# A change to a kernel

A Trainium2 kernel in raw Bass. Each change is traced through the code before it is run; then its result is given, and at the end why.

## The inputs

From the reference program:

~~~python
kernel_name = 'mk_vit_tower_postln_d4_tok_img1024_r4_c03c64'
~~~

The reference program's inputs, by name, type and shape:

~~~text
x: float32 [32, 3, 128, 128]
L0_tok_W: float32 [256, 768]
L0_tok_b: float32 [256]
L0_attn_qkv_w: float32 [768, 256]
L0_attn_q_norm_w: float32 [16]
L0_attn_q_norm_b: float32 [16]
L0_attn_k_norm_w: float32 [16]
L0_attn_k_norm_b: float32 [16]
L0_attn_proj_w: float32 [256, 256]
L0_attn_proj_b: float32 [256]
L0_ffn_norm_scale: float32 [256]
L0_ffn_w_router: float32 [8, 256]
L0_ffn_w_up: float32 [8, 1408, 256]
L0_ffn_w_down: float32 [8, 256, 704]
L1_attn_Wq: float32 [256, 256]
L1_attn_Wk: float32 [256, 256]
L1_attn_Wv: float32 [256, 256]
L1_attn_Wo: float32 [256, 256]
L1_attn_Wbet: float32 [256, 16]
L1_attn_Wf: float32 [256, 16]
L1_attn_norm_w: float32 [256]
L1_ffn_W_r: float32 [256, 256]
L1_ffn_W_k: float32 [256, 256]
L1_ffn_W_v: float32 [256, 256]
L1_ffn_mu_r: float32 [256]
L1_ffn_mu_k: float32 [256]
L2_attn_w_qkv: float32 [768, 256]
L2_attn_w_out: float32 [256, 256]
L2_ffn_controller: float32 [256, 16, 4]
L2_ffn_f1: float32 [256, 16, 4, 64]
L2_ffn_f2: float32 [16, 4, 64, 256]
L2_ffn_bias: float32 [16, 4, 64]
L3_attn_W: float32 [256, 256]
L3_attn_b: float32 [256]
L3_ffn_weight_int8: int8 [256, 256]
L3_ffn_weight_scale: float32 [256, 1]
L3_ffn_bias: float32 [256]
~~~

## The kernel

This version passes the check below. Parts that the changes do not touch are left out, as marked.

~~~python
from contextlib import ExitStack
import concourse.bass as bass
from concourse import mybir
ALU = mybir.AluOpType
ACT = mybir.ActivationFunctionType
AX = mybir.AxisListType
F32 = mybir.dt.float32
BF16 = mybir.dt.bfloat16
I32 = mybir.dt.int32
U32 = mybir.dt.uint32
I8 = mybir.dt.int8
P = 128
# ... lines 13 to 26 left out
E = 8
HID = 704
HIDC = -(-HID // P)
HLAST = HID - (HIDC - 1) * P
SLOTS = 40
USED = 2 * T + E - 1
# ... lines 33 to 38 left out
class Tally:
    def __init__(self, eng, sem, turn=0, per=0):
        self.eng, self.sem, self.base, self.n = eng, sem, turn * per, 0
    def mark(self, ins):
        ins.then_inc(self.sem, 1)
        self.n += 1
# ... lines 45 to 48 left out
def bcast(ap, axis, n):
    ap = ap.unsqueeze(axis)
    shape = [int(s) for s in ap.shape]
    shape[axis] = n
    return ap.to_broadcast(shape)
# ... lines 54 to 66 left out
def keep_warm(pe, out, ident, times):
    for _ in range(times):
        pe.matmul(out, ident, ident, start=True, stop=True, skip_group_check=True)
def transposes(pe, out, src, ident, chunks):
    for c in range(chunks):
        ins = pe.transpose(out[:, c, :], src[:, c * P:(c + 1) * P], ident)
# ... lines 73 to 119 left out
def attention_act(act, sem, turn, p, s, B, stage, scale):
# ... lines 121 to 129 left out
    if stage in ("exp_a", "exp_b"):
# ... lines 131 to 133 left out
        for k in range(2):
            r = 2 * half + k
            ins = act.activation(pt[:, r, :, :], B[r].rearrange("p (c n) -> p c n", c=HC), ACT.Exp, scale=scale)
# ... lines 137 to 143 left out
def attention_dve(dve, sem, turn, p, s, B, tally, stage):
# ... lines 145 to 154 left out
    if stage == "divide":
        dve.wait_ge(sem("o_made"), v)
        o = heads(B[1])
        tally.mark(dve.reciprocal(s["den"], o[:, :, HD]))
        tally.settle()
        dve.tensor_tensor(s["o"].rearrange("p (h x) -> p h x", h=HEADS), o[:, :, 0:HD], bcast(s["den"], 2, HD),
# ... lines 161 to 179 left out
        ins = pe.transpose(out[:, c * P:(c + 1) * P], probs[:, c * P:(c + 1) * P], ident)
# ... lines 181 to 205 left out
def vit_tower(nc, io, out):
    ctx = ExitStack()
    with ctx:
        def sb(name, shape, dt=F32, where=ctx):
            return where.enter_context(nc.sbuf_tensor(name, shape, dt))
        banks = ctx.enter_context(nc.psum_tensor("banks", [P, 8, 512], F32))
        H = sb("H", [P, T, D])
        ident = sb("ident", [P, P])
# ... lines 214 to 216 left out
        const_in = ctx.enter_context(nc.semaphore("routing_in"))
        xn_rows = nc.dram_tensor("xn_rows", (T * P, D), F32).ap()
        token_rows = nc.dram_tensor("token_rows", ((2 * T + USED) * P, D), F32).ap()
# ... lines 220 to 224 left out
        const = routing_constants(nc, ctx)
# ... lines 226 to 228 left out
        def fetch_constants(sp):
            for name in const:
                sp.dma_start(const[name][:], io[name]).then_inc(const_in, 16)
        embed_and_first_attention(nc, io, banks, H, ident, minus_half, loaded, scores_all, top, which, xn_rows, fetch_constants,
                                  first_constants)
        vit_rest(nc, io, banks, H, ident, ident_bf, minus_half, const, const_in, scores_all, top, which, gate, xn_rows,
# ... lines 235 to 238 left out
def embed_and_first_attention(nc, io, banks, H, ident, minus_half, loaded, scores_all, top, which, xn_rows, fetch_constants, first_constants):
    with ExitStack() as ctx:
        def sb(name, shape, dt=F32):
            return ctx.enter_context(nc.sbuf_tensor(name, shape, dt))
        sem = Sems(nc, ctx, "a")
# ... lines 244 to 307 left out
        with nc.Block() as block:
# ... lines 309 to 353 left out
            def _(pe):
# ... lines 355 to 445 left out
                def warm(bank, times):
                    def step(t):
                        keep_warm(pe, banks[:, bank, 0:P], ident[:, :], times.get(t, 0))
# ... lines 449 to 456 left out
            def _(act):
# ... lines 458 to 470 left out
                def exponent(t):
                    act.wait_ge(sem("shifted"), t + 1)
                    act.activation(probs[:, :], probs[:, :], ACT.Exp, scale=HD ** -0.5).then_inc(sem("probs"), 1)
                def head_guess(t):
# ... lines 475 to 477 left out
                    act.activation(log_var[:, :], hs[:, :], ACT.Ln, bias=head_eps[:, :], scale=1.0 / HD
                                   ).then_inc(sem("head_log"), 1)
                    act.wait_ge(sem("head_log"), t + 1)
                    act.activation(guess[:, :], log_var[:, :], ACT.Exp, scale=-0.5).then_inc(sem("head_guess"), 1)
# ... lines 482 to 498 left out
                def copy_qk(t):
                    act.wait_ge(sem("qkT_made"), t + 1)
                    act.activation(QT[:, :, :], halves(QKT[:, 0:D]), ACT.Identity, bias=head_w[:, 1:2],
                                   scale=head_w[:, 0:1]).then_inc(sem("qT_copied"), 1)
                    for e in range(2):
                        ins = act.activation(KT[:, :, :, e, :].rearrange("p c i k -> p (c i) k"),
                                             QKT[:, D:2 * D].rearrange("p (c k) -> p c k", k=TOK), ACT.Identity,
                                             bias=k_cols[:, 1, e:e + 1], scale=k_cols[:, 0, e:e + 1])
                    ins.then_inc(sem("kT_copied"), 1)
                def rms(t):
# ... lines 509 to 511 left out
                    act.activation(sq2[:, :], H[:, t, :], ACT.Square, accum_out=ss[:, :]).then_inc(sem("rms_sum"), 1)
# ... lines 513 to 518 left out
            def _(dve):
# ... lines 520 to 532 left out
                def shift(t):
# ... lines 534 to 539 left out
                    dve.tensor_tensor(by_head_key(probs[:, :]), scores_view(S), bcast(by_head(neg[:, :]), 3, TOK),
# ... lines 541 to 551 left out
                def normed(t):
                    dve.wait_ge(sem("ln_rstd"), t + 1)
                    dve.tensor_scalar(H[:, t, :], r[:, :], agg[:, 0:1], agg[:, 1:2], ALU.subtract, ALU.mult
                                      ).then_inc(sem("ln_done"), 1)
                def scale_heads(t):
                    dve.wait_ge(sem("head_guess"), t + 1)
                    dve.tensor_tensor(newton[:, :], guess[:, :], guess[:, :], ALU.mult).then_inc(sem("newton_a"), 1)
                    dve.wait_ge(sem("newton_a"), t + 1)
                    dve.wait_ge(sem("head_var"), t + 1)
                    dve.scalar_tensor_tensor(out=newton[:, :], in0=newton[:, :], scalar=-0.5, in1=head_var[:, :],
                                             op0=ALU.mult, op1=ALU.mult).then_inc(sem("newton_b"), 1)
                    dve.wait_ge(sem("newton_b"), t + 1)
                    dve.scalar_tensor_tensor(out=rstd[:, :], in0=newton[:, :], scalar=1.5, in1=guess[:, :],
                                             op0=ALU.add, op1=ALU.mult).then_inc(sem("head_rstd"), 1)
                    dve.wait_ge(sem("head_rstd"), t + 1)
                    if t:
                        dve.wait_ge(sem("qkT_made"), t)
                    dve.tensor_tensor(per_head(qk[:, :]), per_head(QK), bcast(rstd[:, :], 2, HD), ALU.mult
                                      ).then_inc(sem("qk_scaled"), 1)
                def copy_PT(t):
                    dve.wait_ge(sem("PT_made"), t + 1)
                    dve.tensor_copy(PT[:, 4:8, :].rearrange("p c n -> p (c n)"), PTB[:, 4 * P:8 * P]
                                    ).then_inc(sem("PT_high"), 1)
                def rms(t):
                    dve.wait_ge(sem("rms_sum"), t + 1)
                    dve.tensor_scalar(ss[:, :], ss[:, :], 1.0 / D, 1e-6, ALU.mult, ALU.add).then_inc(sem("rms_ready"), 1)
                def divide(t):
                    dve.wait_ge(sem("o_made"), t + 1)
                    dve.reciprocal(den[:, :], out_view(O)[:, :, HD]).then_inc(sem("den"), 1)
                    dve.wait_ge(sem("den"), t + 1)
                    if t:
                        dve.wait_ge(sem("oT_made"), t)
                    dve.tensor_tensor(per_head(o[:, :]), out_view(O)[:, :, 0:HD], bcast(den[:, :], 2, HD), ALU.mult
                                      ).then_inc(sem("o_divided"), 1)
                def scaled(t):
                    dve.wait_ge(sem("rms_rstd"), t + 1)
                    dve.scalar_tensor_tensor(out=xn_all[:, t, :], in0=H[:, t, :], scalar=ss[:, :], in1=rms_w[:, :],
                                             op0=ALU.mult, op1=ALU.mult).then_inc(sem("xn_made"), 1)
                def keep_scores(lo, hi):
                    dve.wait_ge(sem("routed"), hi)
                    dve.tensor_copy(scores_all[:, lo:hi, :].rearrange("p t e -> p (t e)"), ROUTED[:, lo * E:hi * E]
                                    ).then_inc(sem("scores_kept"), 1)
                    dve.wait_ge(sem("scores_kept"), 1 if hi < T else 2)
                    for t in range(lo, hi):
                        ins = dve.max(top[:, t, :], scores_all[:, t, :])
                    ins.then_inc(sem("tops"), 1)
                    dve.wait_ge(sem("tops"), 1 if hi < T else 2)
                    for t in range(lo, hi):
                        ins = dve.max_index(which[:, t, :], top[:, t, :], scores_all[:, t, :])
                    ins.then_inc(sem("choices"), 1)
                def first_scores(t):
                    if t == T - 1:
                        keep_scores(0, T - 2)
                dve.memset(minus_half[:, :], -0.5).then_inc(sem("half_set"), 1)
                dve.memset(head_eps[:, :], 1e-5).then_inc(sem("eps_set"), 1)
                for b in VB:
                    dve.memset(b[:], 0.0).then_inc(sem("VB_zero"), 1)
                dve.wait_ge(sem("VB_zero"), 2)
                for i, b in enumerate(VB):
                    for e in range(2):
                        ins = dve.memset(b[e * TOK:(e + 1) * TOK, :, :, e, HD], 1.0)
                ins.then_inc(sem("VB_cleared"), 1)
                dve.wait_ge(sem("second_weights"), 16 * len(second))
                heads = w_qkv[:, :, 0:2 * D].rearrange("p c (h x) -> p c h x", x=HD)
                dve.tensor_reduce(w_mean[:, :, :], heads, AX.X, ALU.add).then_inc(sem("w_sums"), 1)
                dve.wait_ge(sem("w_sums"), 1)
                dve.tensor_scalar(w_mean[:, :, :], w_mean[:, :, :], 1.0 / HD, None, ALU.mult).then_inc(sem("w_means"), 1)
                dve.wait_ge(sem("w_means"), 1)
                for c in range(DC):
                    ins = dve.tensor_tensor(heads[:, c, :, :], heads[:, c, :, :], bcast(w_mean[:, c, :], 2, HD),
                                            ALU.subtract)
                ins.then_inc(sem("weights_centred"), 1)
                dve.tensor_scalar(k_cols[:, 0, :], parity[:, :], head_w[:, 2:3], None, ALU.mult)
                dve.wait_ge(sem("k_bias_made"), 1)
                dve.tensor_scalar(k_cols[:, 1, :], parity[:, :], QKT[:, 0:1], None, ALU.mult).then_inc(sem("k_cols"), 1)
                dve.wait_ge(sem("first_weights"), 16 * len(first))
                dve.wait_ge(sem("third_weights"), 16 * len(third))
                ticks([(0, embedded), (2, add), (1, shift), (0, head_sums), (2, normed), (0, scale_heads), (1, copy_PT),
                       (2, rms), (1, divide), (1, first_scores), (2, scaled)])
                keep_scores(T - 2, T)
DEEP = 3
ROWS = 4
# ... lines 634 to 639 stand in the diff
    def sb(name, shape, dt=F32):
        return ctx.enter_context(nc.sbuf_tensor(name, shape, dt))
    return {"ramp": sb("ramp", [P, E]), "before": sb("before", [P, P], BF16), "ones": sb("ones", [P, P], BF16),
            "keep": sb("keep", [P, E * T]), "keep_e": sb("keep_e", [P, E]), "full": sb("full", [P, T]),
            "tile_no": sb("tile_no", [P, SLOTS]), "row_no": sb("row_no", [P, P]),
            "slot_start": sb("slot_start", [P, USED]), "pair_start": sb("pair_start", [P, PAIRS]),
            "lane": sb("lane", [P, 1]), "dump": sb("dump", [P, USED])}
def expert_layer(nc, ctx, sem, io, banks, ident, const, const_in, scores_all, top, which, gate, xn_rows, token_rows,
                 early_loads):
    def sb(name, shape, dt=F32):
        return ctx.enter_context(nc.sbuf_tensor(name, shape, dt))
    w_up = [sb(f"w_up{p}", [P, DC, 2 * HID]) for p in range(DEEP)]
    w_down = [sb(f"w_down{p}", [P, HIDC, D]) for p in range(DEEP)]
    rows = [sb(f"rows{p}", [P, D]) for p in range(ROWS)]
    rowsT = [sb(f"rowsT{p}", [P, DC, P]) for p in range(2)]
    silu = [sb(f"silu{p}", [P, HIDC, P]) for p in range(2)]
    hT = [sb(f"hT{p}", [P, HIDC, P]) for p in range(2)]
    res = [sb(f"res{p}", [P, D]) for p in range(KEPT)]
    which_f = sb("which_f", [P, T, 2])
    hot = sb("hot", [P, 2, T, E])
    both = sb("both", [P, T, E], BF16)
    shifted = sb("shifted", [P, T, E])
    total = sb("total", [P, T])
    tiles_before = sb("tiles_before", [P, E, T])
    per_tile = sb("per_tile", [P, E, T])
    cmp = sb("cmp", [P, E, T])
    need, ends, first = (sb(n, [P, E]) for n in ("need", "ends", "first"))
    where = sb("where", [P, T, E])
    picked = sb("picked", [P, 2, T, E])
    slot = sb("slot", [P, PAIRS])
    slot_at = sb("slot_at", [P, PAIRS])
    row = sb("row", [P, PAIRS])
    past = sb("past", [P, SLOTS, E])
    tile_f = sb("tile_f", [P, SLOTS])
    tile_at = sb("tile_at", [P, SLOTS], I32)
    row_hot = sb("row_hot", [P, PAIRS, P], BF16)
# ... lines 676 to 681 stand in the diff
    NAMES = banks[:, 6, 0:USED]
    UP = [banks[:, 3 * p:3 * p + 3, :].rearrange("p b n -> p (b n)")[:, 0:2 * HID] for p in range(2)]
    Y = banks[:, 6, 0:D]
    XT = banks[:, 7, 0:D]
    FULL = HIDC - 1
    def sync(sp):
        sp.wait_ge(sem("tile_at"), 1)
        for j in range(USED):
            p = j % DEEP
            e = sp.value_load(tile_at[0:1, j:j + 1], min_val=0, max_val=E - 1)
            if j == 1:
                sp.wait_ge(sem("rows0"), 16)
            if j >= DEEP:
                sp.wait_ge(sem("up_made"), j - DEEP + 1)
            sp.dma_start(w_up[p][:, :, :], io["up_w"][:, bass.ds(e, 1), :, :].rearrange("p e c n -> p (e c) n")
                         ).then_inc(sem(f"up_in{p}"), 16)
            if j == 8:
                early_loads(sp)
    def gpsimd(pool):
        def fetch_down(j):
            p = j % DEEP
            e = pool.value_load(tile_at[0:1, j:j + 1], min_val=0, max_val=E - 1)
            if j >= DEEP:
                pool.wait_ge(sem("y_made"), j - DEEP + 1)
            pool.dma_start(w_down[p][:, :, :],
                           io["down_w"][:, bass.ds(e, 1), :, :].rearrange("p e c n -> p (e c) n")
                           ).then_inc(sem(f"down_in{p}"), 16)
        def gather(j):
            if j >= ROWS:
                pool.wait_ge(sem("rowsT_made"), j - ROWS + 1)
            pool.indirect_dma_start(
                out=rows[j % ROWS][:, :], out_offset=None, in_=xn_rows,
                in_offset=bass.IndirectOffsetOnAxis(ap=source[:, j:j + 1].bitcast(U32), axis=0)
            ).then_inc(sem(f"rows{j % ROWS}"), 16)
        def send(j):
            pool.wait_ge(sem("y_copied"), j + 1)
            pool.indirect_dma_start(
                out=token_rows, out_offset=bass.IndirectOffsetOnAxis(ap=target[:, j:j + 1].bitcast(U32), axis=0),
# ... lines 720 to 726 stand in the diff
        gather(1)
        fetch_down(1)
        gather(2)
# ... lines 730 to 739 stand in the diff
    def all_sent(eng):
        for p in range(KEPT):
            eng.wait_ge(sem(f"sent{p}"), 16 * len(range(p, USED, KEPT)))
    def tensor(pe):
        def turn_rows(j):
            pe.wait_ge(sem(f"rows{j % ROWS}"), 16 * (j // ROWS) + 16)
            if j:
                pe.wait_ge(sem("rowsT_copied"), j)
            transposes(pe, XT.rearrange("p (c n) -> p c n", c=DC), rows[j % ROWS], ident[:, :], DC
                       ).then_inc(sem("rowsT_made"), 1)
        def up(j):
            w, x, out = w_up[j % DEEP], rowsT[j % 2], UP[j % 2]
            pe.wait_ge(sem(f"up_in{j % DEEP}"), 16 * (j // DEEP) + 16)
            pe.wait_ge(sem("rowsT_copied"), j + 1)
            if j >= 2:
                pe.wait_ge(sem("h_made"), j - 1)
            for m in range(2 * FULL + 1):
                for c in range(DC):
                    ins = pe.matmul(out[:, m * P:(m + 1) * P], w[:, c, m * P:(m + 1) * P], x[:, c, :],
                                    start=(c == 0), stop=(c == 1))
                if m == 3:
                    ins.then_inc(sem("gate_made"), 1)
                if m == 7:
                    ins.then_inc(sem("tail_made"), 1)
            ins.then_inc(sem("up_made"), 1)
        def down(j):
            pe.wait_ge(sem(f"down_in{j % DEEP}"), 16 * (j // DEEP) + 16)
            pe.wait_ge(sem("h_made"), j + 1)
            if j:
                pe.wait_ge(sem("y_copied"), j)
            for c in range(HIDC):
                ins = pe.matmul(Y, hT[j % 2][:, c, :], w_down[j % DEEP][:, c, :], start=(c == 0), stop=(c == FULL))
            ins.then_inc(sem("y_made"), 1)
        pe.wait_ge(const_in, 16 * len(const))
        pe.wait_ge(sem("both_hot"), 1)
        m = both[:, :, :].rearrange("p t e -> p (t e)")
        pe.matmul(rank_bank, const["before"][:, :], m, start=True, stop=True)
        pe.matmul(total_bank, const["ones"][:, :], m, start=True, stop=True).then_inc(sem("ranks"), 1)
# ... lines 778 to 789 stand in the diff
        pe.wait_ge(sem("h_padded"), 2)
        for j in range(USED):
            if j + 2 < USED:
                turn_rows(j + 2)
            if j + 1 < USED:
                up(j + 1)
            down(j)
    def scalar(act):
        def copy_rows(j):
            act.wait_ge(sem("rowsT_made"), j + 1)
            if j >= 2:
                act.wait_ge(sem("up_made"), j - 1)
            act.copy(rowsT[j % 2][:, :, :].rearrange("p c n -> p (c n)"), XT).then_inc(sem("rowsT_copied"), 1)
        def gate_values(j):
            out, s = UP[j % 2], silu[j % 2]
            act.wait_ge(sem("gate_made"), j + 1)
            if j >= 2:
                act.wait_ge(sem("h_made"), j - 1)
            act.activation(s[:, 0:4, :].rearrange("p c n -> p (c n)"), out[:, 0:4 * P], ACT.Silu)
            act.wait_ge(sem("tail_made"), j + 1)
            act.activation(s[:, 4, :], out[:, 4 * P:5 * P], ACT.Silu)
            act.activation(s[0:HLAST, 5, :], out[HLAST:P, 5 * P:6 * P], ACT.Silu).then_inc(sem("silu"), 1)
        act.wait_ge(sem("scores_shifted"), 1)
        act.activation(shifted[:, :, :], shifted[:, :, :], ACT.Exp).then_inc(sem("scores_exp"), 1)
# ... lines 814 to 822 stand in the diff
        gate_values(0)
        for j in range(USED):
            if j + 2 < USED:
                copy_rows(j + 2)
            if j + 1 < USED:
                gate_values(j + 1)
    def choose_slots(dve, tally):
        tally.mark(dve.tensor_copy(which_f[:, :, :], which[:, :, 0:2]))
        tally.settle()
        dve.wait_ge(const_in, 16 * len(const))
        for k in range(2):
            tally.mark(dve.tensor_tensor(hot[:, k, :, :], bcast(const["ramp"][:, :], 1, T), bcast(which_f[:, :, k], 2, E),
                                         ALU.is_equal))
        tally.settle()
        dve.tensor_tensor(both[:, :, :], hot[:, 0, :, :], hot[:, 1, :, :], ALU.add).then_inc(sem("both_hot"), 1)
        dve.tensor_tensor(shifted[:, :, :], scores_all[:, :, :], bcast(top[:, :, 0], 2, E), ALU.subtract
                          ).then_inc(sem("scores_shifted"), 1)
        dve.tensor_tensor(gate[:, 1, :], top[:, :, 1], top[:, :, 0], ALU.subtract).then_inc(sem("tops_shifted"), 1)
        dve.wait_ge(sem("ranks"), 1)
        tally.mark(dve.tensor_copy(per_tile[:, :, :], total_bank.rearrange("p (t e) -> p e t", e=E)))
        tally.settle()
        tally.mark(dve.tensor_tensor_scan(tiles_before[:, :, :].rearrange("p e t -> p (e t)"), const["keep"][:, :],
                                          per_tile[:, :, :].rearrange("p e t -> p (e t)"), 0.0, ALU.mult, ALU.add))
        tally.settle()
        tally.mark(dve.tensor_tensor(cmp[:, :, :], bcast(tiles_before[:, :, T - 1], 2, T),
                                     bcast(const["full"][:, :], 1, E), ALU.is_gt))
        tally.settle()
        tally.mark(dve.tensor_reduce(need[:, :], cmp[:, :, :], AX.X, ALU.add))
        tally.mark(dve.tensor_tensor(tiles_before[:, :, :], tiles_before[:, :, :], per_tile[:, :, :], ALU.subtract))
        tally.settle()
        tally.mark(dve.tensor_tensor_scan(ends[:, :], const["keep_e"][:, :], need[:, :], 0.0, ALU.mult, ALU.add))
        tally.settle()
        tally.mark(dve.tensor_tensor(first[:, :], ends[:, :], need[:, :], ALU.subtract))
        tally.mark(dve.tensor_tensor(where[:, :, :], rank_bank.rearrange("p (t e) -> p t e", e=E),
                                     tiles_before[:, :, :].rearrange("p e t -> p t e"), ALU.add))
        tally.settle()
        tally.mark(dve.tensor_scalar(first[:, :], first[:, :], float(P), -MIDDLE, ALU.mult, ALU.add))
        tally.settle()
        tally.mark(dve.tensor_tensor(where[:, :, :], where[:, :, :], bcast(first[:, :], 1, T), ALU.add))
        tally.settle()
        for k in range(2):
            tally.mark(dve.tensor_tensor(picked[:, k, :, :], hot[:, k, :, :], where[:, :, :], ALU.mult))
        tally.settle()
        tally.mark(dve.tensor_reduce(slot[:, :].rearrange("p (k t) -> p k t", k=2), picked[:, :, :, :], AX.X, ALU.add))
        tally.settle()
    def choose_experts(dve, tally):
        tally.mark(dve.tensor_tensor(past[:, :, :], bcast(const["tile_no"][:, :], 2, E), bcast(ends[:, :], 1, SLOTS),
                                     ALU.is_ge))
        tally.settle()
# ... lines 872 to 889 stand in the diff
        dve.wait_ge(sem("names"), 1)
        tally.mark(dve.tensor_scalar(source[:, :], NAMES, float(T * P - 1), None, ALU.add))
        tally.settle()
        dve.tensor_scalar(source[:, :], source[:, :], T * P - 1, None, ALU.bitwise_and).then_inc(sem("source"), 1)
        tally.mark(dve.tensor_scalar(empty[:, :], NAMES, 0.0, None, ALU.is_equal))
        tally.settle()
        tally.mark(dve.tensor_tensor(empty[:, :], empty[:, :], const["dump"][:, :], ALU.mult))
        tally.settle()
        dve.scalar_tensor_tensor(out=target[:, :], in0=NAMES, scalar=-1.0, in1=empty[:, :], op0=ALU.add, op1=ALU.add
                                 ).then_inc(sem("target"), 1)
    def weigh_choices(dve, tally):
        dve.wait_ge(sem("scores_exp"), 1)
        dve.wait_ge(sem("tops_exp"), 1)
        tally.mark(dve.tensor_reduce(total[:, :], shifted[:, :, :], AX.X, ALU.add))
        tally.settle()
        tally.mark(dve.tensor_scalar(total[:, :], total[:, :], 2.0, None, ALU.mult))
        tally.settle()
        tally.mark(dve.reciprocal(gate[:, 0, :], total[:, :]))
        tally.settle()
        tally.mark(dve.tensor_tensor(gate[:, 1, :], gate[:, 1, :], gate[:, 0, :], ALU.mult))
        tally.settle()
    def vector(dve):
        def hidden(j):
            out, s, h = UP[j % 2], silu[j % 2], hT[j % 2]
            dve.wait_ge(sem("silu"), j + 1)
            if j >= 2:
                dve.wait_ge(sem("y_made"), j - 1)
            dve.tensor_tensor(h[0:HLAST, 5, :], out[0:HLAST, 5 * P:6 * P], s[0:HLAST, 5, :], ALU.mult)
            dve.tensor_tensor(h[:, 4, :], out[:, 6 * P:7 * P], s[:, 4, :], ALU.mult)
            dve.wait_ge(sem("up_made"), j + 1)
            dve.tensor_tensor(h[:, 0:4, :].rearrange("p c n -> p (c n)"), out[:, 7 * P:11 * P],
                              s[:, 0:4, :].rearrange("p c n -> p (c n)"), ALU.mult).then_inc(sem("h_made"), 1)
        def result(j):
            dve.wait_ge(sem("y_made"), j + 1)
            if j >= KEPT:
                dve.wait_ge(sem(f"sent{j % KEPT}"), 16 * (j // KEPT))
            dve.tensor_copy(res[j % KEPT][:, :], Y).then_inc(sem("y_copied"), 1)
        tally = Tally(dve, sem("dve_route"))
        choose_slots(dve, tally)
        name_rows(dve, tally)
        weigh_choices(dve, tally)
        hidden(0)
        for j in range(USED):
            if j + 1 < USED:
                hidden(j + 1)
            result(j)
    return {"sync": sync, "gpsimd": gpsimd, "tensor": tensor, "scalar": scalar, "vector": vector, "all_sent": all_sent}
EARLY = 3
def vit_rest(nc, io, banks, H, ident, ident_bf, minus_half, const, const_in, scores_all, top, which, gate, xn_rows,
             token_rows, spare):
    chains = {n: nc.dram_tensor(f"chains_{n}", (CG, P, HD * TOK), F32).ap() for n in "qkvo"}
    rates = nc.dram_tensor("rates", (CG, IMAGES // CG, HEADS, 2, TOK), F32).ap()
    inter = nc.dram_tensor("inter", (T * GPT, ME, D), F32).ap()
    with ExitStack() as ctx:
        def sb(name, shape, dt=F32):
            return ctx.enter_context(nc.sbuf_tensor(name, shape, dt))
        sem = Sems(nc, ctx, "f")
        for name in ([f"stored_o{g}" for g in range(CG)] + [f"o_in{p}" for p in range(SLOTS_IN)]
                     + [f"in{g}" for g in range(4)] + ["middle_weights", "cleared", "w_o_scaled"]):
            sem(name)
        arena = sb("arena", [P, ARENA])
        weights = middle_weights(arena)
        res_x = [sb(f"res_x{p}", [P, 4, D]) for p in range(3)]
        keep = middle_buffers(res_x)
        VB, x1T, oTc = keep
        w_o, o_norm = weights["delta_o_w"], weights["delta_norm_w"]
        def fetch_weights(sp):
            for name in weights:
                sp.dma_start(weights[name], io[name]).then_inc(sem("middle_weights"), 16)
        def load_o(sp, t):
            load_chains(sp, chains["o"], oTc, t, sem(f"o_in{t % SLOTS_IN}"))
        def first_load(i):
            def load(queue):
                queue.wait_ge(sem("stored_o0"), 16)
                load_image(queue, chains["o"], oTc, 0, i, sem("o_in0"))
            return load
        def clear(pool):
            for b in VB:
                pool.memset(b[:], 0.0).then_inc(sem("cleared"), 1)
            pool.memset(x1T[:, :, :, 0], 0.0).then_inc(sem("cleared"), 1)
# ... lines 970 to 980 left out
        with ExitStack() as work:
# ... lines 982 to 984 left out
            with ExitStack() as buffers:
                experts = expert_layer(nc, buffers, work_sem, io, banks, ident, const, const_in, scores_all, top, which, gate,
# ... lines 987 to 1041 left out
def delta_front_buffers(nc, ctx):
    def sb(name, shape, dt=F32):
        return ctx.enter_context(nc.sbuf_tensor(name, shape, dt))
# ... lines 1045 to 1050 left out
def delta_chain_buffers(nc, ctx):
    def sb(name, shape, dt=F32):
        return ctx.enter_context(nc.sbuf_tensor(name, shape, dt))
# ... lines 1054 to 1060 left out
def delta_layer(nc, sem, io, banks, H, ident, minus_half, token_rows, gate, chains, rates, front, chain, all_sent,
# ... lines 1062 to 1175 left out
    def tensor(pe):
# ... lines 1177 to 1243 left out
        keep_warm(pe, banks[:, 7, 0:P], ident[:, :], 42)
# ... lines 1245 to 1298 left out
        keep_warm(pe, banks[:, 4, 0:P], ident[:, :], 44)
    def scalar(act):
        def norm(t):
            act.wait_ge(sem("ln_shift"), t + 1)
            act.activation(H[:, t, :], H[:, t, :], ACT.Identity, bias=shift[:, t:t + 1],
                           scale=agg[:, t, 1:2]).then_inc(sem("ln_done"), 1)
# ... lines 1305 to 1327 left out
        def rates_of(g):
# ... lines 1329 to 1331 left out
            act.activation(rate_made[:, :], rate_bank(), ACT.Tanh, scale=0.5).then_inc(sem("rate_made"), 1)
# ... lines 1333 to 1340 left out
        def scaled_values(t, dst):
            for g in range(CG):
                ins = act.activation(dst[:, g, :], v[:, g, :, t], ACT.Copy, scale=rn[:, g, t:t + 1])
# ... lines 1344 to 1349 left out
        def fade(t, h):
# ... lines 1351 to 1354 left out
            for g in (2 * h, 2 * h + 1):
                ins = act.activation(S[t % 2][:, g, :, :].rearrange("p v k -> p (v k)"),
                                     S[(t + 1) % 2][:, g, :, :].rearrange("p v k -> p (v k)"), ACT.Copy,
                                     scale=rate[:, g, 1, t:t + 1])
# ... lines 1359 to 1368 left out
        def mean_out():
            act.wait_ge(sem("o_summed"), 1)
            act.activation(n2[:, :, summed_early], o_n2(), ACT.Identity, scale=1.0 / HD, bias=small[:, 0:1]
                           ).then_inc(sem("on_mean"), 1)
        def guess(at, n):
            act.activation(rn[:, :, at], n2[:, :, at], ACT.Ln).then_inc(sem("on_log"), 1)
            act.wait_ge(sem("on_log"), n)
            act.activation(rn[:, :, at], rn[:, :, at], ACT.Exp, scale=-0.5).then_inc(sem("on_guess"), 1)
# ... lines 1377 to 1478 left out
    def vector(dve):
# ... lines 1480 to 1494 left out
        def newton(x, y, z):
            once.mark(dve.tensor_tensor(z, y, y, ALU.mult))
            once.settle()
            once.mark(dve.scalar_tensor_tensor(out=z, in0=z, scalar=-0.5, in1=x, op0=ALU.mult, op1=ALU.mult))
            once.settle()
            once.mark(dve.scalar_tensor_tensor(out=y, in0=z, scalar=1.5, in1=y, op0=ALU.add, op1=ALU.mult))
            once.settle()
        def sum_keys(g):
# ... lines 1503 to 1506 left out
            once.mark(dve.tensor_scalar(n2[:, g, :], n2[:, g, :], 1e-12, None, ALU.add))
            once.settle()
            x, y = n2[:, g, :].bitcast(I32), rn[:, g, :].bitcast(I32)
            once.mark(dve.tensor_scalar(y, x, 1, None, ALU.logical_shift_right))
            once.settle()
            once.mark(dve.tensor_scalar(y, y, -1.0, float(0x5F3759DF), ALU.mult, ALU.add))
# ... lines 1513 to 1515 left out
        def scale_keys(g):
            dve.wait_ge(sem(f"rates{g}"), 16)
            once.mark(dve.tensor_scalar(rate[:, g, 1, :], rate[:, g, 1, :], 0.5, 0.5, ALU.mult, ALU.add))
            by_rate = f[:, 0, g % 2, :]
            once.settle()
            once.mark(dve.scalar_tensor_tensor(out=by_rate, in0=rn[:, g, :], scalar=-1.0, in1=rate[:, g, 1, :],
# ... lines 1522 to 1526 left out
            once.mark(dve.tensor_tensor(link[:, g, :], by_rate, rn[:, g, :], ALU.mult))
            once.settle()
            once.mark(dve.tensor_tensor(by_rate[:, 1:], link[:, g, 1:], rate[:, g, 1, 0:TOK - 1], ALU.mult))
            once.settle()
        def make_ka(g, a, b):
            once.mark(dve.tensor_tensor(ka[:, a:b, g, :].rearrange("p t d -> p d t"), k[:, g, :, a:b],
                                        bcast(f[:, 0, g % 2, a:b], 1, HD), ALU.mult))
# ... lines 1534 to 1541 left out
        def read_keys(t):
            if t >= 3:
                dve.wait_ge(sem("u_made"), t - 2)
            for h in range(2):
                dve.wait_ge(sem(f"state{h}"), t - 1)
                dve.tensor_tensor(prod[t % 2][:, halves[h], :, 0:HD], S[t % 2][:, halves[h], :, :],
                                  bcast(ka[:, t, halves[h], :], 2, HD), ALU.mult).then_inc(sem(f"prod_made{h}"), 1)
        def read_queries(j):
# ... lines 1550 to 1553 left out
            dve.tensor_tensor(products[:, n % 2, 0:DIRECT * HD, :, j % 2].rearrange("p (g v) k -> p g v k", g=DIRECT),
                              S[j % 2][:, 0:DIRECT, :, :], bcast(qt[:, j, 0:DIRECT, :], 2, HD), ALU.mult
                              ).then_inc(sem("q_made"), 1)
        def read_last(j):
# ... lines 1558 to 1560 left out
            once.mark(dve.tensor_tensor(prod[j % 2][:, :, :, 0:HD], S[j % 2], bcast(qt[:, j, :, :], 2, HD), ALU.mult))
# ... lines 1562 to 1584 left out
        for n, (a, b) in enumerate(LASTS):
            dve.wait_ge(sem("last_squared"), n + 1)
            once.mark(dve.tensor_reduce(n2[:, :, a:b], last_squares[n].rearrange("p g d t -> p g t d"), AX.X, ALU.add))
# ... lines 1588 to 1593 left out
        for g in range(CG):
            dve.tensor_tensor(o[:, g, :, :], o[:, g, :, :], bcast(rn[:, g, :], 1, HD), ALU.mult
                              ).then_inc(sem(f"normed_o{g}"), 1)
    def gpsimd(pool):
# ... lines 1598 to 1610 left out
        def read_copy(j):
# ... lines 1612 to 1615 left out
            pool.tensor_tensor(products[:, n % 2, DIRECT * HD:CG * HD, :, j % 2], Sc[j % 2],
                               bcast(qt[:, j, DIRECT, :], 1, HD), ALU.mult).then_inc(sem("q_copy_made"), 1)
# ... lines 1618 to 1632 left out
        def correct(t):
            pool.tensor_tensor(prod[t % 2][:, :, :, HD], u[(t + 1) % 2], bcast(link[:, :, t], 2, HD), ALU.mult
                               ).then_inc(sem("corrected"), 1)
        def make_outer(t):
            pool.tensor_tensor(outer[t % 2], bcast(kt[:, t, :, :], 2, HD), bcast(u[t % 2], 3, HD), ALU.mult
# ... lines 1638 to 1696 left out
def middle_layers(nc, io, banks, H, ident, ident_bf, minus_half, keep, perm_t, sel, weights, next_o, o_in, fetch_more):
    with ExitStack() as ctx:
        def sb(name, shape, dt=F32):
            return ctx.enter_context(nc.sbuf_tensor(name, shape, dt))
        sem = Sems(nc, ctx, "b")
# ... lines 1702 to 1753 left out
        with nc.Block() as block:
# ... lines 1755 to 1762 left out
            def _(pool):
                def difference(t):
# ... lines 1765 to 1769 left out
                    pool.tensor_tensor(diff[:, :, :, :].rearrange("p c i t -> p (c i) t"), now, old, ALU.subtract
# ... lines 1771 to 1784 left out
            def _(pe):
# ... lines 1786 to 1887 left out
                def warm(bank, times):
                    def step(t):
                        keep_warm(pe, banks[:, bank, 0:P], ident[:, :], times.get(t, 0))
                    return step
                end = T - 1
                keep_warm(pe, banks[:, 0, 0:P], ident[:, :], 3)
# ... lines 1894 to 1898 left out
            def _(act):
# ... lines 1900 to 1910 left out
                def gates(t):
# ... lines 1912 to 1915 left out
                    act.activation(kr[:, :, :], halves(K), ACT.Relu).then_inc(sem("k_relu"), 1)
                    act.activation(gate[:, :], R, ACT.Tanh, scale=0.5).then_inc(sem("r_gate"), 1)
# ... lines 1918 to 1922 left out
                def exponent(t):
                    act.wait_ge(sem("shifted"), t + 1)
                    act.activation(probs[:, :], probs[:, :], ACT.Exp, scale=HD ** -0.5).then_inc(sem("probs"), 1)
# ... lines 1926 to 1937 left out
                def copy_qk(t):
# ... lines 1939 to 1942 left out
                    for e in range(2):
                        ins = act.activation(KT[:, :, :, e, :].rearrange("p c i k -> p (c i) k"),
                                             QKT[:, D:2 * D].rearrange("p (c k) -> p c k", k=TOK), ACT.Copy,
                                             scale=parity[:, e:e + 1])
# ... lines 1947 to 1965 left out
            def _(dve):
# ... lines 1967 to 1974 left out
                def normed(n, dst, r, t):
                    dve.wait_ge(sem(f"ln{n}_rstd"), t + 1)
                    dve.tensor_scalar(dst, r[:, :], agg[n][:, 0:1], agg[n][:, 1:2], ALU.subtract, ALU.mult
# ... lines 1978 to 1992 left out
                def shift(t):
# ... lines 1994 to 1999 left out
                    dve.tensor_tensor(by_head_key(probs[:, :]), scores_view(S), bcast(by_head(neg[:, :]), 3, TOK),
# ... lines 2001 to 2009 left out
                def permutation(t):
# ... lines 2011 to 2016 left out
                    dve.tensor_tensor(perm_t[:, t, :].rearrange("p (g t) -> p g t", t=GROUP),
                                      logits[:, :].rearrange("p (g t) -> p g t", t=GROUP),
                                      bcast(best[:, :], 2, GROUP), ALU.is_equal).then_inc(sem("perm"), 1)
# ... lines 2020 to 2036 left out
                def divide(t):
# ... lines 2038 to 2042 left out
                    dve.tensor_tensor(per_head(o[:, :]), out_view(O)[:, :, 0:HD], bcast(den[:, :], 2, HD), ALU.mult
                                      ).then_inc(sem("o_divided"), 1)
                def spread_perm(t):
# ... lines 2046 to 2048 left out
                    dve.tensor_tensor(spread[t % 2][:, :, :], bcast(PERM[:, 0:ME], 1, 4), bcast(in_quad[:, :], 2, ME),
# ... lines 2050 to 2057 left out
def last_layers(nc, io, banks, H, ident, ident_bf, minus_half, sel, perm_t, f1, f2, f_in, inter, res, spare):
    with ExitStack() as ctx:
        def sb(name, shape, dt=F32):
            return ctx.enter_context(nc.sbuf_tensor(name, shape, dt))
        sem = Sems(nc, ctx, "z")
# ... lines 2063 to 2079 left out
        scale = sb("scale_q", [P, 1])
# ... lines 2081 to 2084 left out
        bias = sb("bias_q", [P, DC])
# ... lines 2086 to 2091 left out
        weights = [(w_lam, "lam_w"), (b_lam, "lam_b"), (w8, "int8_w"), (w_scale, "int8_scale"), (bias, "int8_b")]
# ... lines 2093 to 2118 left out
        with nc.Block() as block:
# ... lines 2120 to 2153 left out
            def _(pe):
# ... lines 2155 to 2234 left out
                def stay_warm(t):
                    keep_warm(pe, banks[:, 3, 0:P], ident[:, :], 2)
# ... lines 2237 to 2242 left out
                keep_warm(pe, banks[:, 0, 0:P], ident[:, :], 42)
                ticks([(0, mix_back), (4, turn_y), (2, lam_logits), (1, turn_x)], 4)
                keep_warm(pe, banks[:, 3, 0:P], ident[:, :], 18)
# ... lines 2246 to 2248 left out
                keep_warm(pe, banks[:, 3, 0:P], ident[:, :], 4)
                ticks([(0, turn_q), (1, int_sums), (2, turn_v), (0, stay_warm)], 2)
            @block.scalar
            def _(act):
                def relu(q):
# ... lines 2254 to 2256 left out
                    for j in range(2):
                        ins = act.activation(inner[q % 2][:, j, :], banks[:, q % 2, j * P:(j + 1) * P], ACT.Relu,
                                             bias=mote_bias[:, 2 * q + j:2 * q + j + 1])
# ... lines 2260 to 2267 left out
                def normed(n, dst, r, t):
                    act.wait_ge(sem(f"ln{n}_shift"), t + 1)
                    act.activation(dst, r, ACT.Identity, bias=shift[n][t % 2][:, :],
                                   scale=agg[n][t % 2][:, 1:2]).then_inc(sem(f"ln{n}_done"), 1)
# ... lines 2272 to 2281 left out
                def gate(t):
# ... lines 2283 to 2285 left out
                    for m in range(DC):
                        ins = act.activation(lam[t % 2][:, m, :, 1:TOK + 1], spread(lam_bank(t)[:, m * P:(m + 1) * P]),
                                             ACT.Sigmoid, bias=b_lam[:, m:m + 1])
# ... lines 2289 to 2291 left out
                def copy_qT(t):
# ... lines 2293 to 2296 left out
                    act.activation(flat(qT[t % 2]), q_bank(t), ACT.Identity, bias=unmagic[:, 0:1]
                                   ).then_inc(sem("qT_copied"), 1)
                def dequantize(t):
# ... lines 2300 to 2302 left out
                    for m in range(DC):
                        ins = act.activation(vT[t % 2][:, m, :], lam_bank(t)[:, m * P:(m + 1) * P], ACT.Identity,
                                             bias=bias[:, m:m + 1], scale=w_scale[:, m:m + 1])
                    ins.then_inc(sem("dequantized"), 1)
                def odd_third_norm(t):
                    if t % 2:
# ... lines 2309 to 2311 left out
                        act.activation(res_q[1], r3[1][:, :], ACT.Identity, bias=shift[3][1][:, :],
                                       scale=agg[3][1][:, 1:2]).then_inc(sem("third1"), 1)
# ... lines 2314 to 2326 left out
            def _(pool):
# ... lines 2328 to 2340 left out
                def steps_of_x(t):
# ... lines 2342 to 2345 left out
                    pool.tensor_tensor(segments(y[t % 2])[:, :, 1:TOK + 1], x_now[:, :, 0:TOK], x_now[:, :, 1:TOK + 1],
                                       ALU.subtract).then_inc(sem("stepped"), 1)
                def third_norm(t):
# ... lines 2349 to 2357 left out
                    pool.tensor_scalar(res_q[t % 2][:, :], r3[t % 2][:, :], agg[3][t % 2][:, 0:1],
                                       agg[3][t % 2][:, 1:2], ALU.subtract, ALU.mult).then_inc(sem("third0"), 1)
# ... lines 2360 to 2368 left out
            def _(dve):
# ... lines 2370 to 2425 left out
                dve.tensor_reduce(scale[:, :], banks[:, 2, 0:P], AX.X, ALU.max).then_inc(sem("largest_of_all"), 1)
                dve.wait_ge(sem("largest_of_all"), 1)
                dve.tensor_scalar(scale[:, :], scale[:, :], 1.0 / 127.0, 1e-5, ALU.mult, ALU.max
                                  ).then_inc(sem("scale"), 1)
                dve.wait_ge(sem("scale"), 1)
                dve.reciprocal(inv[:, :], scale[:, :]).then_inc(sem("inv"), 1)
                dve.wait_ge(sem("weights"), 16 * len(weights))
                dve.tensor_scalar(w_scale[:, :], w_scale[:, :], scale[:, 0:1], None, ALU.mult
# ... lines 2434 to 2442 left out
def laid_out_more(inputs, a, rows, wide, tok):
# ... lines 2444 to 2467 left out
    return {
# ... lines 2469 to 2482 left out
        "row_no": line(np.arange(P)),
        "slot_start": line(P * np.arange(USED)),
        "pair_start": line(P * np.arange(2 * T)),
        "lane": (tok[:, None] + 1).astype(np.float32),
        "dump": (2 * T * P + 1 + np.arange(USED)[None, :] * P + tok[:, None]).astype(np.float32),
# ... lines 2488 to 2558 left out
~~~

## The check

Each version is built for the chip and then run in the instruction-level simulator with its race detector on. The run must end, and the outputs must be finite and agree with the reference within bounds. A version can fail by a data race, a semaphore race, a deadlock, NaN or inf, wrong values, a read of memory that it has not written, or a refusal by the build. The simulator fills memory that was never written with NaN and refuses most reads of bytes that still belong to an earlier tile.

## Change 1, to the kernel above

~~~diff
--- before.py
+++ after.py
@@ -634,6 +634,7 @@
 KEPT = 8
 PAIRS = 2 * T
 LOT = PAIRS // 4
+ACT_LOT = 3
 MIDDLE = P / 2 - 0.5
 WHOLE = 1.5 * 2.0 ** 23 * P
 def routing_constants(nc, ctx):
@@ -676,6 +677,7 @@
     slot_hot = sb("slot_hot", [P, PAIRS, USED], BF16)
     named = sb("named", [P, 2, PAIRS, USED], BF16)
     empty = sb("empty", [P, USED])
+    distance = silu[0][:, :, :].rearrange("p c n -> p (c n)").bitcast(BF16)[:, 0:LOT * P].rearrange("p (i r) -> p i r", r=P)
     source = sb("source", [P, USED], I32)
     target = sb("target", [P, USED], I32)
     rank_bank, total_bank = banks[:, 0, 0:T * E], banks[:, 1, 0:T * E]
@@ -720,7 +722,9 @@
                 in_=res[j % KEPT][:, :], in_offset=None).then_inc(sem(f"sent{j % KEPT}"), 16)
         for p in range(2):
             pool.memset(hT[p][HLAST:P, FULL, :], 0.0).then_inc(sem("h_padded"), 1)
-        pool.wait_ge(sem("tile_at"), 1)
+        pool.wait_ge(sem("h_padded"), 2)
+        pool.wait_ge(const_in, 16 * len(const))
+        name_pairs(pool)
         fetch_down(0)
         pool.wait_ge(sem("source"), 1)
         gather(0)
@@ -730,10 +734,11 @@
         fetch_down(2)
         gather(3)
         pool.wait_ge(sem("target"), 1)
+        gather(4)
         for j in range(DEEP, USED):
+            if j + 2 < USED:
+                gather(j + 2)
             fetch_down(j)
-            if j + 1 < USED:
-                gather(j + 1)
             send(j - DEEP)
         for j in range(USED - DEEP, USED):
             send(j)
@@ -778,12 +783,15 @@
         pe.wait_ge(sem("pair_named"), 1)
         pe.wait_ge(sem("lane_named"), 1)
         for i in range(PAIRS):
-            if i % LOT == 0:
+            if i == ACT_LOT * LOT:
+                pe.wait_ge(sem("act_row_hot"), 1)
+            elif i % LOT == 0:
                 pe.wait_ge(sem("row_hot"), i // LOT + 1)
             for n in range(2):
                 ins = pe.matmul(NAMES, row_hot[:, i, :], named[:, n, i, :], start=(i == 0 and n == 0),
                                 stop=(i == PAIRS - 1 and n == 1))
         ins.then_inc(sem("names"), 1)
+        keep_warm(pe, banks[:, 2, 0:P], ident[:, :], 8)
         turn_rows(0)
         turn_rows(1)
         up(0)
@@ -814,9 +822,17 @@
         act.wait_ge(sem("tops_shifted"), 1)
         act.activation(gate[:, 1, :], gate[:, 1, :], ACT.Exp).then_inc(sem("tops_exp"), 1)
         act.wait_ge(const_in, 16 * len(const))
+        act.wait_ge(sem("row"), 1)
+        for i in range(LOT):
+            ins = act.activation(distance[:, i, :], const["row_no"][:, :], ACT.Square, scale=-1.0,
+                                 bias=row[:, ACT_LOT * LOT + i:ACT_LOT * LOT + i + 1])
+        ins.then_inc(sem("distance"), 1)
         act.wait_ge(sem("slot_hot"), 1)
         act.activation(named[:, 1, :, :], slot_hot[:, :, :], ACT.Copy, scale=const["lane"][:, 0:1]
                        ).then_inc(sem("lane_named"), 1)
+        act.wait_ge(sem("distance"), 1)
+        act.activation(row_hot[:, ACT_LOT * LOT:PAIRS, :], distance[:, :, :], ACT.Relu, scale=-1.0, bias=1.0
+                       ).then_inc(sem("act_row_hot"), 1)
         act.preload_act_table_set("silu_and_others")
         copy_rows(0)
         copy_rows(1)
@@ -872,18 +888,20 @@
         tally.mark(dve.tensor_reduce(tile_f[:, :], past[:, :, :], AX.X, ALU.add))
         tally.settle()
         dve.tensor_scalar(tile_at[:, :], tile_f[:, :], float(E - 1), None, ALU.min).then_inc(sem("tile_at"), 1)
+    def name_pairs(pool):
+        pool.wait_ge(sem("slot_hot"), 1)
+        pool.tensor_tensor(named[:, 0, :, :], slot_hot[:, :, :], bcast(const["pair_start"][:, :], 2, USED), ALU.mult
+                           ).then_inc(sem("pair_named"), 1)
     def name_rows(dve, tally):
         tally.mark(dve.tensor_scalar(slot_at[:, :], slot[:, :], WHOLE, WHOLE, ALU.add, ALU.subtract))
         tally.settle()
-        tally.mark(dve.scalar_tensor_tensor(out=row[:, :], in0=slot[:, :], scalar=MIDDLE, in1=slot_at[:, :], op0=ALU.add,
-                                            op1=ALU.subtract))
+        dve.scalar_tensor_tensor(out=row[:, :], in0=slot[:, :], scalar=MIDDLE, in1=slot_at[:, :], op0=ALU.add,
+                                 op1=ALU.subtract).then_inc(sem("row"), 1)
         dve.tensor_tensor(slot_hot[:, :, :], bcast(const["slot_start"][:, :], 1, PAIRS), bcast(slot_at[:, :], 2, USED),
                           ALU.is_equal).then_inc(sem("slot_hot"), 1)
         choose_experts(dve, tally)
-        dve.wait_ge(sem("slot_hot"), 1)
-        dve.tensor_tensor(named[:, 0, :, :], slot_hot[:, :, :], bcast(const["pair_start"][:, :], 2, USED), ALU.mult
-                          ).then_inc(sem("pair_named"), 1)
-        for i in range(4):
+        dve.wait_ge(sem("row"), 1)
+        for i in range(ACT_LOT):
             at = slice(i * LOT, (i + 1) * LOT)
             dve.tensor_tensor(row_hot[:, at, :], bcast(const["row_no"][:, :], 1, LOT), bcast(row[:, at], 2, P),
                               ALU.is_equal).then_inc(sem("row_hot"), 1)
~~~

### Trace

1. Hunks in order.
 - a: `ACT_LOT = 3` is added beside `LOT = PAIRS // 4`.
 - b: `distance` is a bf16 view over `silu[0]`, `LOT * P` elements per partition.
 - c: the pool prologue loses `pool.wait_ge(sem("tile_at"), 1)` and gains waits on `h_padded` 2 and `const_in`, then `name_pairs(pool)`.
 - d: the pool loop adds `gather(4)` and runs `gather(j + 2)` before `fetch_down(j)`.
 - e: PE waits `act_row_hot` for pair `3 * LOT`, and `row_hot` for the other lots. It adds `keep_warm` on bank 2.
 - f: ACT computes `distance` from `row` and `row_no`, then writes `row_hot` from pair `3 * LOT` to the end.
 - g: `name_rows` marks `row` by a semaphore, drops the `named[:, 0]` product and makes three lots. The product moves to the pool in `name_pairs`.

2. Sizes. `USED = 2 * T + E - 1` and `SLOTS = 40` with E = 8 suggest T = 16, so USED = 39, PAIRS = 32 and LOT = 8. The line that sets T is left out. With those numbers `distance` takes 8 * 128 * 2 = 2048 bytes. `silu[0]` holds 6 * 128 * 4 = 3072 bytes per partition, so the view fits and no allocation grows.

3. Who orders the pool's first read of `tile_at`? `fetch_down(0)` starts with `e = pool.value_load(tile_at[0:1, j:j + 1], ...)`. In the old code the line directly ahead was `pool.wait_ge(sem("tile_at"), 1)`. In the new code the pool's waits before it in this prologue are `h_padded` >= 2, `const_in` >= 16 * len(const), and, inside `name_pairs`, `slot_hot` >= 1. `fetch_down` itself adds only the `y_made` wait for j >= DEEP, and that one comes after the load.

4. The writer side. On the DVE, `name_rows` issues `slot_at`, `row`, and then `slot_hot` with `.then_inc(sem("slot_hot"), 1)`. Only after that does it call `choose_experts`: `past`, settle, `tile_f`, settle, then `dve.tensor_scalar(tile_at[:, :], ...).then_inc(sem("tile_at"), 1)`. So `slot_hot` = 1 says nothing about `tile_at`, which is produced three DVE instructions later. Could `const_in` or `h_padded` carry the order? The first comes from the constant DMAs and the second from the pool's own memsets. Neither follows `tile_at`.

5. Does the pool product delay the load enough? It covers 32 * 39 = 1248 elements, and at about 2.6 cycles each that is near 2.7 us, while the DVE needs `past` over 320 elements, a reduce and a 40-element op. That may make the value right in time, if the load waits for the product. The code has no wait on `pair_named` on the pool, though, and the Trainium skill page on PSUM separates sequencer instructions from engine instructions: the sequencer waits only for earlier ones to be dispatched, not completed. Whichever way timing falls, there is no semaphore edge from the DVE write to the pool read. The old wait was the only one. The next pool wait, `sem("source")`, stands after `fetch_down(0)`. It covers `fetch_down(1)` and later ones, since `source` follows `tile_at` on the DVE through settled steps, but not the first.

6. Does `sync` help? It waits `tile_at` for its own queue. Nothing passes from `sync` to the pool before `fetch_down(0)`. The read of `tile_at[0:1, 0:1]` is therefore unordered with the DVE's write of the same bytes.

7. Pool loop. `gather(4)` waits `rowsT_made` >= 1, made by `turn_rows(0)`, which needs `rows0` = 16 from `gather(0)`. For j = 3, `gather(5)` waits for 2, given by `turn_rows(1)`. For j = 20, `gather(22)` waits for 19, made in PE iteration 16 by `turn_rows(18)`, ahead of the `y_made` >= 18 that `fetch_down(20)` needs. For j = 36, `gather(38)` waits 35. For j = 37 and 38 nothing is gathered. Every index 0 to 38 is gathered once. No cycle appears: `send(0)` comes after `fetch_down(3)`, whose `y_made` 1 does not need a send, and `result` first waits `sent0` at j = 8.

8. Semaphore reuse in the gathers: `rows0` goes to 32 only after `turn_rows(0)` has passed its wait for 16. The sync wait of 16 at j = 1 can be met only after `gather(0)` reached full count, because `gather(4)` starts only after that. No ambiguity.

9. PE waits: i = 0, 8, 16 wait `row_hot` 1, 2, 3, and i = 24 takes the `act_row_hot` branch. The DVE increments `row_hot` three times. The counts agree.

10. ACT arithmetic: `Square(-row_no + row)` gives 0 on a match and at least 1 elsewhere if `row` is integral. bf16 rounding keeps 0 and 1 exact and larger squares above 1. `Relu(1 - d)` gives 1 or 0. The ACT waits `row` 1 first, then `distance` 1 before reading it. The next writer of `silu[0]` is `gate_values(0)` on the same in-order engine, behind `gate_made`. That depends on `up(0)`, after `names`, after `act_row_hot`. The reuse is ordered.

11. `named[:, 0]` is written by the pool and `named[:, 1]` by ACT, with disjoint halves. PE waits `pair_named` and `lane_named`. The pool operands are all in SBUF, none in PSUM, which GpSimd cannot access. `const["pair_start"]` is covered by the `const_in` wait, and `slot_hot` by its own.

12. `keep_warm` on bank 2 precedes `up(0)` on the same engine, and readers of UP[0] wait `gate_made` or `silu`. Ranks use banks 0 and 1, NAMES uses bank 6. No conflict is seen.

13. Weighing. The aliasing, the counts and the gather order hold. The one fault is the pool's `value_load` of `tile_at[0:1, 0:1]` in `fetch_down(0)`, with its wait removed and only `slot_hot`, which precedes the write, in its place. It lacks an edge on every schedule, so a race detector should report it. A never-written read is the secondary form if the load runs early, and wrong values are less likely. The forecast is a data race.

Verdict before the run: it fails with a data race (chance of passing: 4 in 100).

### Result

The version read memory that it had not written, or went out of bounds.

~~~text
RuntimeError: Attempt to read data for sbuf tensor tile_at (id: 128) accessed memory that's uninitialized
~~~

## Trying a fix

Steps 3 to 5 found it: `tile_at` in the message is what the pool's `value_load` in `fetch_down(0)` reads before the DVE writes it. A repair must order that load after the write; `wait_ge(sem("tile_at"), 1)` after `name_pairs(pool)` leaves the product's early start alone.

~~~diff
--- before.py
+++ after.py
@@ -726,4 +726,5 @@
         pool.wait_ge(const_in, 16 * len(const))
         name_pairs(pool)
+        pool.wait_ge(sem("tile_at"), 1)
         fetch_down(0)
         pool.wait_ge(sem("source"), 1)
~~~

The wait gives the first load an edge from the DVE write, and every later pool load follows it. No cycle arises: `choose_experts` reaches `tile_at` without `pair_named`, and the pool product needs only `slot_hot` and constants. No count or allocation changes. The remaining risk is a fault that the early stop hid, in the bf16 view over `silu[0]`, the ACT lot or the deeper gathers; the orders and counts printed for them hold. Chance of passing: 90 in 100.

The patched version passed the check.

The run confirms that the one wait is enough for the check; the patched version was not run on a chip. The patch cures the fault: it puts back the edge that the kernel had before the change, now behind `name_pairs(pool)`. It gives up no part of the change, only a first load ahead of `tile_at`, which could not be right. No hunk was tested alone.

## Why change 1 failed

The rule comes from the code: a read on another engine, with no barrier between, needs a wait that follows its write, and a count raised by the same producer before that write does not stand in for it. Before the change `pool.wait_ge(sem("tile_at"), 1)` stood directly ahead of `fetch_down(0)` and protected the load.

A chip could be harmed too, since the Trainium skill's big-picture page says engines synchronize only through semaphores: the expert index for `j = 0` could come from stale bytes and fetch the wrong `down_w` block (not run).

The trace in hindsight. Steps 3 to 6 found the missing edge, but step 13 put the wrong form first: it forecast a data race and called the unwritten read "the secondary form if the load runs early". That rests on step 5, which weighed whether the product of about 2.7 us "may make the value right in time, if the load waits for the product".

The same step quotes the rule that settles it: the sequencer waits only for earlier instructions to be dispatched. No wait on `pair_named` stands on the pool, so the product likely delays the load by nothing. Its start is tied to `slot_hot`, and the write lies three DVE instructions beyond that. The read before the write was therefore the expected order. `tile_at` is a fresh `sb("tile_at", [P, SLOTS], I32)` whose one printed writer is that DVE instruction, which makes such a read an unwritten one.

The recounts in steps 2, 7 and 9 hold: 2048 of 3072 bytes, waits 1, 2, 19 and 35, and three `row_hot` increments. The 2048 bytes and the last gather index rest on T = 16, which step 2 infers because the line that sets T is left out. The patched version passed with these parts unchanged, and no second fault showed.

To carry over. When a change removes or replaces the wait ahead of a read on another engine, check that some remaining wait follows the write of the bytes read; an earlier result of the same producer does not. If the read is expected to come before the first write ever made there in the simulated run, expect an unwritten read rather than a reported race, and count no delay from a compute instruction merely dispatched ahead of a sequencer load.
